# A change to a kernel

A Trainium2 kernel in raw Bass. Each change is traced through the code before it is run; then its result is given, and at the end why.

## The inputs

From the reference program:

~~~python
kernel_name = 'mk_adj_resnorm_d2_adj_r2_0e04cb'
~~~

The reference program's inputs, by name, type and shape:

~~~text
x: float32 [64, 128, 256]
adj: int32 [64, 128, 128]
L0_gnn_Wq: float32 [256, 256]
L0_gnn_Wk: float32 [256, 256]
L0_gnn_Wv: float32 [256, 256]
L0_gnn_Wo: float32 [256, 256]
L1_gnn_attn_w: float32 [3, 512]
L1_gnn_attn_b: float32 [3]
L1_gnn_W1: float32 [3, 256, 1024]
L1_gnn_b1: float32 [3, 1024]
L1_gnn_W2: float32 [3, 1024, 256]
L1_gnn_b2: float32 [3, 256]
L1_gnn_g1: float32 [3, 256]
L1_gnn_beta1: float32 [3, 256]
L1_gnn_g2: float32 [3, 256]
L1_gnn_beta2: float32 [3, 256]
~~~

## The kernel

This version passes the check below. Parts that the changes do not touch are left out, as marked.

~~~python
from contextlib import ExitStack
import concourse.bass as bass
from concourse import mybir
F32 = mybir.dt.float32
F32R = mybir.dt.float32r
I32 = mybir.dt.int32
ALU = mybir.AluOpType
ACT = mybir.ActivationFunctionType
P = 128
GROUP = 4
EPS = 1e-5
MASKED = -1e30
FFB = [0, 1, 2, 0, 1, 2, 0, 1]
START = 1
# ... lines 15 to 21 left out
def gnn_kernel(nc, x_in, xT_in, adj, Wq, Wk, Wv, Wo, attn_w, attn_b, W1, b1c, W2, b2, g1, g1c, beta1, beta1c, g2, beta2, out):
    B, N, D = x_in.shape
    L, _, F = W1.shape
# ... lines 25 to 28 left out
    NG = B // GROUP
    TOK = GROUP * N
    T = L * NG
    SCALE = 1.0 / float(DK) ** 0.5
    assert N == P and KT == 2 and TOK == 512 and FT == 8 and NG % 2 == 0
    hist = nc.dram_tensor("hist", [T + NG, GROUP, N, D], F32).ap()
    mask_hist = nc.dram_tensor("mask_hist", [NG, GROUP, N, N], F32).ap()
    x_g = x_in.rearrange("(t j) p d -> t j p d", j=GROUP)
    adj_g = adj.rearrange("(t j) p m -> t j p m", j=GROUP)
    out_g = out.rearrange("(t j) p d -> t j p d", j=GROUP)
    def layer_of(t):
        l = t >> (NG.bit_length() - 1)
        return l if isinstance(l, int) else nc.s_assert_within(
            l, 0, L - 1, skip_runtime_bounds_check_because="t is a step, below L * NG")
    def block_of(dram, t):
        return dram[bass.ds(t, 1)].rearrange("o j p d -> p (o j) d")
    with ExitStack() as whole:
        def tensor_maker(ctx, stage=""):
            return lambda name, shape, dt=F32: ctx.enter_context(nc.sbuf_tensor(stage + name, shape, dt))
        def sem_maker(ctx):
            return lambda *names: [ctx.enter_context(nc.semaphore(n)) for n in names]
        sb, sems = tensor_maker(whole), sem_maker(whole)
        ps = whole.enter_context(nc.psum_tensor("ps", [P, 8, 512], F32))
        ident = sb("ident", [P, P])
        b1_cols = sb("b1_cols", [P, L, FT])
        g1_cols = sb("g1_cols", [P, L, KT])
        beta1_cols = sb("beta1_cols", [P, L, KT])
        affine = sb("affine", [P, L, 5, D])
        b2_rows = sb("b2_rows", [P, L, D])
        half_neg = sb("half_neg", [P, GROUP])
        eps = sb("eps", [P, GROUP])
# ... lines 60 to 62 left out
        mv = [sb(f"mv{i}", [P, GROUP, 2]) for i in range(2)]
        inv = sb("inv", [P, 4, GROUP])
        xo = [sb(f"xo{i}", [P, GROUP, D]) for i in range(2)]
# ... lines 66 to 70 left out
        g_ld = sems("g_ld_even", "g_ld_odd")
        m_ld = sems("m_ld_even", "m_ld_odd")
        mask1_st = sems("mask1_st_even", "mask1_st_odd")
        mv_out, ln_chain, ln_out = sems("mv_out", "ln_chain", "ln_out")
        ident_set, const_ld, w_ld, aff_set = sems("ident_set", "const_ld", "w_ld", "aff_set")
        stored = sems("stored_even", "stored_odd")
# ... lines 77 to 80 left out
        def load_step(e, t, par, half):
            e.wait_ge(stored[par], START + 16 * (half + 1))
            e.dma_start(gx[par][:, :, 0:D], block_of(hist, t)).then_inc(g_ld[par], 16)
# ... lines 84 to 87 left out
            e.dma_start(gmask[par][:], block_of(mask_hist, t & (NG - 1))).then_inc(m_ld[par], 16)
# ... lines 89 to 91 left out
        def hold_dve(e, sem, value):
            e.wait_ge(sem, value)
            n = holds["dve"] = holds["dve"] + 1
            e.memset(fence_dve[:, n:n + 1], 0.0)
        def hold_pool(e, sem, value):
            e.wait_ge(sem, value)
            n = holds["pool"] = holds["pool"] + 1
            e.tensor_tensor(fence_pool[:, n:n + 1], half_neg[:, 0:1], half_neg[:, 0:1], ALU.add)
        def layernorm_on_pool(e, chain, n0, stats, inv, y, dest, done=None):
            e.tensor_tensor(inv[:, 0, :], stats[:, :, 1], eps[:], ALU.add).then_inc(chain, 1)
            e.tensor_scalar(inv[:, 1, :], stats[:, :, 0], -1.0, None, ALU.mult).then_inc(chain, 1)
            e.wait_ge(chain, n0 + 1)
            e.tensor_tensor(inv[:, 2, :], inv[:, 0, :], half_neg[:], ALU.pow).then_inc(chain, 1)
            e.wait_ge(chain, n0 + 3)
            e.tensor_tensor(inv[:, 3, :], inv[:, 1, :], inv[:, 2, :], ALU.mult).then_inc(chain, 1)
            hold_pool(e, chain, n0 + 4)
            for j in range(GROUP):
                last = e.tensor_scalar(dest[:, j, :], y[:, j, 0:D], inv[:, 2, j:j + 1], inv[:, 3, j:j + 1],
                                       ALU.mult, ALU.add)
            last.then_inc(chain if done is None else done, 1)
        def ln_group(e, t, par):
            e.wait_ge(mv_out, t + 1)
            layernorm_on_pool(e, ln_chain, 4 * t, mv[par], inv, y[par], xo[par], ln_out)
            e.wait_ge(ln_out, START + t + 1)
        with ExitStack() as ctx:
# ... lines 117 to 140 left out
            wa_ld = sems("wqk_ld", "wvo_ld")
            wa_split, xT_ld = sems("wa_split", "xT_ld")
            x_ld = sems("x_ld_even", "x_ld_odd")
            (masks_made, xT_hi_out, xT_lo_out, proj_made, proj_out, s_made, scored, exped,
             pT_made, pT_out_b, pT_out_a, pv_made, den_inv, rden_out, rdenT_made, rdenT_out, att_out,
             attT_hi_out, attT_lo_out, wo_made, y_out, bn_out, eye_made, eye_added) = sems(
# ... lines 147 to 154 left out
            def steps(e, body, first=0):
                with e.Fori(first, NG // 2 - 1) as q:
                    for par in range(2):
                        body(q, par, True, True)
                body(NG // 2 - 1, 0, True, False)
                body(NG // 2 - 1, 1, False, False)
# ... lines 161 to 169 left out
            def _(e):
                def load(t, par):
                    e.dma_start(xl[par][:], block_of(x_g, t)).then_inc(x_ld[par], 16)
                    e.dma_start(adjl[par][:], block_of(adj_g, t)).then_inc(x_ld[par], 16)
# ... lines 174 to 176 left out
                for sem in stored + mask1_st:
                    e.sem_inc(sem, START)
                def on_all(c):
                    return c.rearrange("(o l) d -> o l d", o=1).to_broadcast([P, L, D])
                def load_constants():
                    for n, c in ((0, g1), (1, beta1), (3, g2), (4, beta2)):
                        e.dma_start(affine[:, :, n, :], on_all(c)).then_inc(const_ld, 16)
# ... lines 184 to 189 left out
                e.dma_start(adjl[0][:], block_of(adj_g, 0)).then_inc(x_ld[0], 16)
                e.dma_start(xl[0][:], block_of(x_g, 0)).then_inc(x_ld[0], 16)
# ... lines 192 to 199 left out
                def body(q, par, more, xT_more=True):
                    t = 2 * q + par
                    e.wait_ge(masks_made, 2 * (t + 1))
                    e.dma_start(block_of(mask_hist, t), mask1[par][:]).then_inc(mask1_st[par], 16)
# ... lines 204 to 206 left out
                    if more:
                        e.wait_ge(y_out, START + GROUP * (t + 1))
                        load(t + 2, par)
                    if not isinstance(t, int) or t < NG - 1:
                        e.wait_ge(ln_out, START + t + 1)
                        e.dma_start(block_of(hist, t), xo[par][:]).then_inc(stored[par], 16)
                with e.Fori(0, NG // 2 - 2) as q:
                    for par in range(2):
                        body(q, par, True)
                body(NG // 2 - 2, 0, True)
                body(NG // 2 - 2, 1, True, False)
                for t in range(2):
                    e.wait_ge(mask1_st[t], START + 16)
                    load_step(e, t, t, 0)
                body(NG // 2 - 1, 0, False, False)
                body(NG // 2 - 1, 1, False, False)
                for par in range(2):
                    e.wait_ge(mask1_st[par], START + 16 * (NG // 2))
            @block.gpsimd
            def _(e):
# ... lines 227 to 230 left out
                e.memset(eps[:], EPS)
                e.memset(half_neg[:], -0.5).then_inc(eye_made, 1)
                e.sem_inc(ln_out, START)
                e.wait_ge(eye_made, 2)
                e.wait_ge(ident_set, 1)
                def score_mask(q1, par):
                    hold_pool(e, x_ld[par], 32 * (q1 + 1))
                    for j in range(GROUP):
                        ins = e.tensor_scalar(mask[par][:, j, :], adjl[par][:, j, :], 0.0, -MASKED, ALU.is_equal, ALU.mult)
                    ins.then_inc(masks_made, 1)
                def link_mask(q1, par, t1):
                    for j in range(GROUP):
                        ins = e.tensor_scalar(adj_f[:, j, :], adjl[par][:, j, :], 1.0, None, ALU.mult)
                    ins.then_inc(eye_added, 1)
                    e.wait_ge(eye_added, 2 * t1 + 1)
                    for j in range(GROUP):
                        ins = e.tensor_tensor(eye_sum[:, j, :], adj_f[:, j, :], ident[:], ALU.add)
                    ins.then_inc(eye_added, 1)
                    hold_pool(e, eye_added, 2 * t1 + 2)
                    hold_pool(e, mask1_st[par], START + 16 * q1)
                    for j in range(GROUP):
                        ins = e.tensor_scalar(mask1[par][:, j, :], eye_sum[:, j, :], 0.0, MASKED, ALU.is_le, ALU.mult)
                    ins.then_inc(masks_made, 1)
                PARTS = [(k, slice(n * TOK // 2, (n + 1) * TOK // 2)) for k in range(KT) for n in range(2)]
                def split_xT(t1, par):
                    hold_pool(e, xT_ld, 16 * (t1 + 1))
                    if not isinstance(t1, int) or t1 >= 2:
# ... lines 258 to 263 left out
                    for k, half in PARTS:
                        ins = e.tensor_tensor(lo[:, k, half], xT_raw[:, k, half], hi[:, k, half].bitcast(F32), ALU.subtract)
# ... lines 266 to 270 left out
                def body(q, par, a1, a2):
# ... lines 272 to 280 left out
                    if isinstance(t, int) and t == NG - 1:
                        e.wait_ge(const_ld, 16 * 8)
                        e.tensor_tensor(affine[:, :, 2, :], affine[:, :, 1, :], b2_rows[:], ALU.add).then_inc(aff_set, 1)
                        return
                    e.wait_ge(stored[par], START + 16 * q)
# ... lines 286 to 288 left out
            def _(e):
                e.wait_ge(ident_set, 1)
                def project(t1, par, n, parts=(0, 1)):
# ... lines 292 to 295 left out
                    if 0 in parts and (n >= 2 or not isinstance(t1, int) or t1):
# ... lines 297 to 322 left out
                def output_product(i, has2):
                    if has2:
                        e.wait_ge(scored, i + 3)
                    e.wait_ge(y_out, START + i)
# ... lines 327 to 330 left out
                def body(q, par, a1, a2, before=True):
                    t = 2 * q + par
                    for j, i, has1, (has2, t2, par2, j2) in graphs(q, par, a1):
                        e.wait_ge(exped, 2 * i + 1)
                        e.wait_ge(rdenT_out, START + i)
# ... lines 336 to 340 left out
                        e.wait_ge(att_out, START + i)
# ... lines 342 to 359 left out
                        if has2:
                            e.wait_ge(scored, i + 2)
                            e.wait_ge(y_out, START + i)
# ... lines 363 to 379 left out
            def _(e):
                e.sem_inc(rdenT_out, START)
# ... lines 382 to 415 left out
            def _(e):
                e.sem_inc(y_out, START)
                e.sem_inc(att_out, START)
                def split_weights(n):
                    pair = slice(2 * n, 2 * n + 2)
                    e.wait_ge(wa_ld[n], 32)
                    if n == 0:
                        e.tensor_scalar(w_hi[:, 0], w_raw[:, 0], -SCALE, None, ALU.mult)
                        e.tensor_copy(w_hi[:, 1], w_raw[:, 1]).then_inc(wa_split, 1)
                        e.wait_ge(wa_split, 1)
                        e.scalar_tensor_tensor(out=w_lo[:, 0], in0=w_raw[:, 0], scalar=-SCALE, in1=w_hi[:, 0].bitcast(F32),
                                               op0=ALU.mult, op1=ALU.subtract)
                        e.tensor_tensor(w_lo[:, 1], w_raw[:, 1], w_hi[:, 1].bitcast(F32), ALU.subtract).then_inc(wa_split, 1)
# ... lines 429 to 431 left out
                    e.tensor_tensor(w_lo[:, pair], w_raw[:, pair], w_hi[:, pair].bitcast(F32), ALU.subtract).then_inc(wa_split, 1)
                def masked_scores(i, t_, par, j):
                    if j == 0:
                        e.wait_ge(masks_made, 2 * t_ + 1)
                    hold_dve(e, s_made, i + 1)
                    for h in range(NH):
                        r, c = h % 4, h // 4
                        ins = e.tensor_tensor_reduce(out=probs[j % 2][:, h, :], in0=S[:, r, c * N:(c + 1) * N],
                                                     in1=mask[par][:, j, :], scale=1.0, scalar=-LOWEST,
                                                     op0=ALU.add, op1=ALU.min, accum_out=neg_peak[j % 2][:, h:h + 1])
                    ins.then_inc(scored, 1)
                def statistics(i, par, j):
                    e.wait_ge(y_out, START + i + 1)
                    e.bn_stats(stats[:, j, :], y[par][:, j, :]).then_inc(bn_out, 1)
                    if j == GROUP - 1:
                        hold_dve(e, bn_out, i + 1)
                        for n in range(GROUP):
                            ins = e.bn_aggr(mv[par][:, n, :], stats[:, n, :])
                        ins.then_inc(mv_out, 1)
                def residual(q, i, par, j, before):
                    if j == 0:
                        if before:
                            e.wait_ge(ln_out, START + 2 * q + par - 1)
                        e.wait_ge(x_ld[par], 32 * (q + 1))
                    e.wait_ge(wo_made, i + 1)
                    e.tensor_tensor(y[par][:, j, :], WO, xl[par][:, j, :], ALU.add).then_inc(y_out, 1)
                def body(q, par, a1, a2, before=True):
                    t = 2 * q + par
                    for j, i, _, (has2, t2, par2, j2) in graphs(q, par, a1):
# ... lines 461 to 473 left out
                        e.wait_ge(rdenT_out, START + i + 1)
                        e.wait_ge(pv_made, i + 1)
                        e.scalar_tensor_tensor(out=att[:].rearrange("p k n -> p (k n)"), in0=PB[0][:, 0:D], scalar=0.0,
                                               in1=rdenT[:].rearrange("p k n -> p (k n)"), op0=ALU.max, op1=ALU.mult).then_inc(att_out, 1)
                        e.wait_ge(att_out, START + i + 1)
                        e.tensor_copy(attT[0][:], att[:]).then_inc(attT_hi_out, 1)
                        e.wait_ge(attT_hi_out, i + 1)
                        e.tensor_tensor(attT[1][:], att[:], attT[0][:].bitcast(F32), ALU.subtract).then_inc(attT_lo_out, 1)
# ... lines 482 to 490 left out
                residual(NG // 2 - 1, B - 1, 1, GROUP - 1, True)
                statistics(B - 1, 1, GROUP - 1)
        with ExitStack() as ctx:
            sb = tensor_maker(ctx, "gnn_")
            W = [sb("w1_hi", [P, KT, F], F32R), sb("w1_lo", [P, KT, F], F32R)]
            V = [[sb(f"w2_hi{i}", [P, FT, D], F32R), sb(f"w2_lo{i}", [P, FT, D], F32R)] for i in range(2)]
            x, mask = gx, gmask
            warm = sb("warm", [P, 2])
            junk = sb("junk", [P, GROUP, 2, D])
            s_i = sb("s_i", [P, GROUP])
            s_j = sb("s_j", [P, GROUP])
            u = sb("u", [P, GROUP, N])
            top = sb("top", [P, GROUP])
            small = sb("small", [P, 4, GROUP])
            e1 = sb("e1", [P, GROUP, N])
            pT = sb("pT", [P, GROUP, N])
            rden = sb("grden", [P, GROUP])
            y1 = sb("res1", [P, GROUP, D])
            y2 = sb("res2", [P, GROUP, D])
            norm = sb("norm", [P, GROUP, D])
            n1 = sb("n1", [P, GROUP, D])
            hb = [sb(f"hb{i}", [P, GROUP, D]) for i in range(2)]
            hT = [sb("hT_hi", [P, KT, TOK], F32R), sb("hT_lo", [P, KT, TOK], F32R)]
            g = [sb("g_hi", [P, FT, TOK], F32R), sb("g_lo", [P, FT, TOK], F32R)]
            st1 = sb("st1", [P, GROUP, 6])
            st2 = sb("st2", [P, GROUP, 6])
            mv1 = sb("mv1", [P, GROUP, 2])
            mv2 = sb("mv2", [P, GROUP, 2])
            fin = [sb(f"fin{i}", [P, GROUP, D]) for i in range(2)]
            st3 = sb("st3", [P, GROUP, 6])
# ... lines 521 to 527 stand in the diff
            (w1_hi_set, w1_split, w2_hi_set, w2_split, x_ones, ff1_made, gelu_out, g_lo_out, pT_made, pT_out, agg_made, aij_out, sjT_made,
             u_out, bias_step, bias_out, exp_out, p_out, recip_out, y1_out, bn1_out, mv1_out, ln1, n1_out, hb_out,
             hT_made, hT_hi_out, hT_lo_out, ff2_made, y2_out, bn2_out, mv2_out, ln2, norm2_out, x_out) = sems(
                *("g_" + n for n in (
                    "w1_hi_set", "w1_split", "w2_hi_set", "w2_split", "x_ones", "ff1_made", "gelu_out", "g_lo_out", "pT_made", "pT_out",
                    "agg_made", "aij_out", "sjT_made", "u_out", "bias_step", "bias_out", "exp_out", "p_out",
                    "recip_out", "y1_out", "bn1_out", "mv1_out", "ln1", "n1_out", "hb_out", "hT_made", "hT_hi_out",
                    "hT_lo_out", "ff2_made", "y2_out", "bn2_out", "mv2_out", "ln2", "norm2_out", "x_out")))
            FF1 = [ps[:, i, :] for i in range(3)]
            FF2 = [ps[:, 3, 0:D], ps[:, 4, 0:D]]
            AGG = [ps[:, 5, :], ps[:, 6, :]]
            TB = ps[:, 7, :]
            shift, z = [TB[:, GROUP * i:GROUP * (i + 1)] for i in range(2)]
# ... lines 541 to 546 stand in the diff
                    with e.Fori(l * pairs, (l + 1) * pairs - peel_layer_end) as q:
                        for par in range(2):
                            body(q, par, 3, l, 0, 0)
                    if peel_layer_end:
                        for par in range(2):
                            body((l + 1) * pairs - 1, par, 3, l, 1 + par, 0)
                first = (L - 1) * pairs
                if peel_last_layer:
                    for par in range(2):
                        body(first, par, 3, L - 1, 0, 1 + par)
                with e.Fori(first + peel_last_layer, L * pairs - 2) as q:
                    for par in range(2):
                        body(q, par, 3, L - 1, 0, 3 if peel_last_layer else 0)
                for t in range(T - 4, T):
                    body(t // 2, t % 2, T - 1 - t, L - 1, 0, 3)
            def ahead(q, par, d):
                return 2 * q + (par + d), (par + d) % 2, q + (par + d) // 2
            block = ctx.enter_context(nc.Block())
            @block.sync
            def _(e):
                def load_fin(t, par):
                    e.dma_start(fin[par][:], block_of(hist, t - FIRST)).then_inc(fin_ld[par], 16)
                def load_ahead(q, par):
                    _, _, h1 = ahead(q, par, 1)
                    t3, p3, h3 = ahead(q, par, 3)
                    e.wait_ge(y1_out, GROUP * (2 * q + par + 2))
                    load_step(e, t3, p3, h3)
                def store_x(q, par):
                    t = 2 * q + par
                    e.wait_ge(x_out, t + 1)
                    e.dma_start(block_of(hist, t + NG), xo[par][:]).then_inc(stored[par], 16)
                def store_out(q, par):
                    t = 2 * q + par
                    n = t - FIRST
# ... lines 581 to 587 stand in the diff
                e.dma_start(block_of(hist, NG - 1), xo[1][:]).then_inc(stored[1], 16)
                for t in range(2):
                    e.dma_start(fin[t][:], block_of(hist, t)).then_inc(fin_ld[t], 16)
                e.wait_ge(y1_out, GROUP)
                load_step(e, 2, 0, 1)
                pairs = NG // 2
                def pair_of_steps(q):
                    load_ahead(q, 1)
                    store_x(q, 0)
                    load_ahead(q + 1, 0)
                    store_x(q, 1)
                load_ahead(0, 0)
                with e.Fori(0, L - 1) as l:
                    pair_of_steps(l * pairs)
                    e.wait_ge(w1_split, 2 * (l + 1))
                    load_w1(e, l + 1)
                    pair_of_steps(l * pairs + 1)
                    e.wait_ge(w2_split, l + 1)
                    load_w2(e, l + 1)
                    with e.Fori(2, pairs) as p:
                        pair_of_steps(l * pairs + p)
                first = (L - 1) * pairs
                load_ahead(first, 1)
                with e.Fori(first + 1, L * pairs - 2) as q:
                    for par in range(2):
# ... lines 613 to 623 stand in the diff
                    e.memset(x[par][:, :, D:XW], 1.0).then_inc(x_ones, 1)
                e.wait_ge(stored[1], START + 16 * (NG // 2 - 1))
                ln_group(e, NG - 1, 1)
                e.sem_inc(norm2_out, START)
                e.sem_inc(fin_out, START)
                e.sem_inc(norm3_out, START)
                e.wait_ge(aff_set, 1)
                def row(l, n):
                    return affine[:, bass.ds(l, 1), n, :].rearrange("p o d -> p (o d)")
                def ln_attention(t1, par1):
                    l = layer_of(t1)
                    if not isinstance(t1, int):
                        e.wait_ge(hT_made, 2 * t1)
                    e.wait_ge(mv1_out, t1 + 1)
                    layernorm_on_pool(e, ln1, 5 * t1, mv1, inv, y1, n1, n1_out)
                    e.wait_ge(n1_out, t1 + 1)
                    for j in range(GROUP):
                        ins = e.tensor_tensor(hb[par1][:, j, :], n1[:, j, :], row(l, 0), ALU.mult)
                    ins.then_inc(ln1, 1)
                    e.wait_ge(ln1, 5 * t1 + 5)
                    for j in range(GROUP):
                        ins = e.tensor_tensor(hb[par1][:, j, :], hb[par1][:, j, :], row(l, 2), ALU.add)
                    ins.then_inc(hb_out, 1)
                    e.wait_ge(hb_out, t1 + 1)
                def ln_ffn(t, par, half, last_layer):
                    l = layer_of(t)
                    e.wait_ge(mv2_out, t + 1)
                    layernorm_on_pool(e, ln2, 5 * t, mv2, inv, y2, norm, norm2_out)
                    e.wait_ge(norm2_out, START + t + 1)
                    for j in range(GROUP):
                        ins = e.tensor_tensor(norm[:, j, :], norm[:, j, :], row(l, 3), ALU.mult)
                    ins.then_inc(ln2, 1)
                    e.wait_ge(ln2, 5 * t + 5)
                    e.wait_ge(stored[par], START + 16 * (T // 2 if last_layer else half + NG // 2))
                    for j in range(GROUP):
                        ins = e.tensor_tensor(xo[par][:, j, :], norm[:, j, :], row(l, 4), ALU.add)
                    ins.then_inc(x_out, 1)
                    e.wait_ge(x_out, t + 1)
                def first_w2_lo():
                    hi, lo = V[0]
                    e.wait_ge(w2_hi_set, 1)
                    for m in range(FT):
                        ins = e.tensor_tensor(lo[:, m, :], w2_raw[:, m, :], hi[:, m, :].bitcast(F32), ALU.subtract)
                    ins.then_inc(w2_split, 1)
                def final_sum(t, par, half):
                    e.wait_ge(fin_ld[par], 16 * (half - FIRST // 2 + 1))
                    for j in range(GROUP):
                        ins = e.tensor_tensor(fin[par][:, j, :], fin[par][:, j, :], xo[par][:, j, :], ALU.add)
                    ins.then_inc(fin_sum, 1)
                def final_factors(t1, par1, reused):
                    n = t1 - FIRST
                    e.wait_ge(mv3_out, n + 1)
                    e.tensor_tensor(inv3[:, 0, :], mv3[:, :, 1], eps[:], ALU.add).then_inc(ln3, 1)
                    if reused:
                        e.wait_ge(fin_out, START + n - 1)
                    e.wait_ge(ln3, 3 * n + 1)
                    e.tensor_tensor(affine3[par1][:, 0, :], inv3[:, 0, :], half_neg[:], ALU.pow).then_inc(ln3, 1)
# ... lines 681 to 700 stand in the diff
                    e.wait_ge(p_out, t1 + 1)
                    for j in range(GROUP):
                        mm = e.transpose(TB[:, j * N:(j + 1) * N], e1[:, j, :], ident[:])
                    mm.then_inc(pT_made, 1)
                def aggregate(t1, par1, j):
                    if j == 0:
                        e.wait_ge(pT_out, t1 + 1)
                    if j >= 2:
                        e.wait_ge(y1_out, GROUP * t1 + j - 1)
                    e.matmul(AGG[j % 2][:, 0:XW], pT[:, j, :], x[par1][:, j, :], start=True, stop=True).then_inc(agg_made, 1)
                def spread_sj(t2):
                    e.wait_ge(aij_out, t2 + 1)
                    e.wait_ge(pT_out, t2 - 1)
                    for j in range(GROUP):
                        mm = e.transpose(TB[:, j * N:(j + 1) * N], s_j[:, j:j + 1].to_broadcast([P, N]), ident[:])
                    mm.then_inc(sjT_made, 1)
                def transpose_h(t1):
                    e.wait_ge(n1_out, t1 + 1)
                    for k in range(KT):
                        for j in range(GROUP):
                            mm = e.transpose(HT[k][:, j * N:(j + 1) * N], n1[:, j, k * P:(k + 1) * P], ident[:])
                        mm.then_inc(hT_made, 1)
                def ffn2(t, j, more, layer):
                    W2 = V[layer % 2]
                    e.wait_ge(y2_out, START + GROUP * t + (j - 1 if j >= 2 else 0))
                    terms = [(m, a, b) for m in range(FT) for a, b in ((0, 0), (0, 1), (1, 0))]
                    for n, (m, a, b) in enumerate(terms):
                        if j == 2 and m == FT // 2 and (a, b) == (0, 0) and more >= 1:
                            if more >= 2:
# ... lines 730 to 736 left out
                def body(q, par, more, layer, last_pair, final):
# ... lines 738 to 741 left out
                    if more >= 1:
                        probs_T(t1)
                    e.wait_ge(w1_split, 2 * (layer + 1))
                    for m in range(FT):
# ... lines 746 to 749 left out
                        if more >= 1:
                            for j in {0: (0, 1), 3: (2,), 4: (3,)}.get(m, ()):
                                aggregate(t1, p1, j)
                        if more >= 2 and m == 5:
                            spread_sj(t + 2)
                    e.wait_ge(w2_split, layer + 1)
                    for j in range(GROUP):
                        ffn2(t, j, more, layer)
# ... lines 758 to 773 left out
            def _(e):
# ... lines 775 to 783 left out
                def gelu_table(n):
                    e.activation(warm[:, n:n + 1], half_neg[:, 0:1], ACT.Gelu)
# ... lines 786 to 792 left out
                def final_norm(t0, par):
                    e.wait_ge(norm3_out, START + t0 - FIRST + 1)
                    for j in range(GROUP):
                        ins = e.activation(fin[par][:, j, :], fin[par][:, j, :], ACT.Identity,
                                           bias=affine3[par][:, 1, j:j + 1], scale=affine3[par][:, 0, j:j + 1])
                    ins.then_inc(fin_out, 1)
# ... lines 799 to 805 left out
                def body(q, par, more, layer, last_pair, final):
                    t = 2 * q + par
                    l = layer_of(t)
                    if par == 0:
                        gelu_table(0)
                    if more >= 1:
                        copy_pT(t + 1)
                    for m in range(FT):
                        e.wait_ge(ff1_made, 8 * t + m + 1)
                        bias = b1_cols[:, bass.ds(l, 1), m]
                        e.activation(g[0][:, m, :], FF1[FFB[m]], ACT.Gelu, bias=bias)
                        e.activation(FF1[FFB[m]], FF1[FFB[m]], ACT.Gelu, bias=bias).then_inc(gelu_out, 1)
                    if more >= 2:
                        exps(t + 2)
                    if final == 3:
                        final_norm(t - 2, par)
                    if last_pair == 1:
                        split_w2_hi(layer + 1)
                    if last_pair == 2:
                        split_w1_hi(layer + 1)
                    if more >= 1:
                        hT_hi(t + 1)
                        if par == 0:
                            gelu_table(1)
                split_w1_hi(0)
                split_w2_hi(0)
                exps(0)
                copy_pT(0)
                exps(1)
# ... lines 835 to 841 stand in the diff
                    if j == 0:
                        e.wait_ge(g_ld[par2], 32 * (half2 + 1))
                        if not isinstance(t2, int) or t2:
                            e.wait_ge(sjT_made, t2)
                    for n, s in ((0, s_i), (1, s_j)):
                        ins = e.tensor_tensor_reduce(out=junk[:, j, n, :], in0=x[par2][:, j, 0:D], in1=aw[par2][:, n, :],
                                                     scale=1.0, scalar=0.0, op0=ALU.mult, op1=ALU.add,
                                                     accum_out=s[:, j:j + 1])
                    if j == GROUP - 1:
                        ins.then_inc(aij_out, 1)
                def masked_sums(t2, par2, half2):
                    e.wait_ge(m_ld[par2], 32 * (half2 + 1))
                    hold_dve(e, sjT_made, t2 + 1)
                    for j in range(GROUP):
                        ins = e.tensor_tensor_reduce(out=u[:, j, :], in0=TB[:, j * N:(j + 1) * N], in1=mask[par2][:, j, :],
                                                     scale=1.0, scalar=LOWEST, op0=ALU.add, op1=ALU.max,
                                                     accum_out=top[:, j:j + 1])
                    ins.then_inc(u_out, 1)
                def attention_shifts(t2, par2):
                    e.wait_ge(aij_out, t2 + 1)
                    e.wait_ge(u_out, t2 + 1)
                    e.tensor_scalar(shift, s_i[:], ab[par2][:, 0:1], None, ALU.add).then_inc(bias_step, 1)
                    e.wait_ge(bias_step, 3 * t2 + 1)
                    e.tensor_tensor(z, shift, top[:], ALU.add)
                    e.tensor_tensor(small[:, 0, :], shift, top[:], ALU.add).then_inc(bias_step, 1)
                    e.wait_ge(bias_step, 3 * t2 + 2)
                    e.scalar_tensor_tensor(out=small[:, 1, :], in0=z, scalar=0.2, in1=small[:, 0, :],
                                           op0=ALU.mult, op1=ALU.max).then_inc(bias_step, 1)
                    e.wait_ge(bias_step, 3 * t2 + 3)
                    e.tensor_tensor(small[:, 2, :], shift, small[:, 1, :], ALU.subtract)
                    e.scalar_tensor_tensor(out=small[:, 3, :], in0=shift, scalar=0.2, in1=small[:, 1, :],
                                           op0=ALU.mult, op1=ALU.subtract).then_inc(bias_out, 1)
# ... lines 874 to 877 left out
                def residual1(t1, par1, j):
# ... lines 879 to 883 left out
                    e.scalar_tensor_tensor(out=y1[:, j, :], in0=bank[:, 0:D], scalar=rden[:, j:j + 1],
                                           in1=x[par1][:, j, 0:D], op0=ALU.mult, op1=ALU.add).then_inc(y1_out, 1)
                def stats1(t1, j):
                    e.wait_ge(y1_out, GROUP * t1 + j + 1)
                    e.bn_stats(st1[:, j, :], y1[:, j, :]).then_inc(bn1_out, 1)
                def mean_variance1(t1):
                    hold_dve(e, bn1_out, GROUP * (t1 + 1))
                    for j in range(GROUP):
                        ins = e.bn_aggr(mv1[:, j, :], st1[:, j, :])
                    ins.then_inc(mv1_out, 1)
                def residual2(t, par, j):
                    n = GROUP * t + j
                    if j == 0:
                        e.wait_ge(hb_out, t + 1)
                        e.wait_ge(norm2_out, START + t)
                    e.wait_ge(ff2_made, n + 1)
                    e.tensor_tensor(y2[:, j, :], FF2[j % 2], hb[par][:, j, :], ALU.add).then_inc(y2_out, 1)
                def stats2(t, j):
                    e.wait_ge(y2_out, START + GROUP * t + j + 1)
                    e.bn_stats(st2[:, j, :], y2[:, j, :]).then_inc(bn2_out, 1)
                def gelu_lo(t, m):
                    e.wait_ge(gelu_out, 8 * t + m + 1)
                    e.tensor_tensor(g[1][:, m, :], FF1[FFB[m]], g[0][:, m, :].bitcast(F32), ALU.subtract).then_inc(g_lo_out, 1)
                def hT_lo(t1):
                    for k in range(KT):
                        e.wait_ge(hT_hi_out, 2 * t1 + k + 1)
                        e.tensor_tensor(hT[1][:, k, :], HT[k], hT[0][:, k, :].bitcast(F32), ALU.subtract).then_inc(hT_lo_out, 1)
                def final_statistics(q, par):
                    t1, p1, _ = ahead(q, par, -1)
                    n = t1 - FIRST
                    e.wait_ge(fin_sum, n + 1)
                    for j in range(GROUP):
                        ins = e.bn_stats(st3[:, j, :], fin[p1][:, j, :])
                    ins.then_inc(bn3_out, 1)
                    e.wait_ge(norm3_out, START + n)
                    hold_dve(e, bn3_out, n + 1)
# ... lines 920 to 925 stand in the diff
                    for m in range(0, FT, 2):
                        ins = e.tensor_tensor(lo[:, m:m + 2, :], w2_raw[:, m:m + 2, :], hi[:, m:m + 2, :].bitcast(F32),
                                              ALU.subtract)
                    ins.then_inc(w2_split, 1)
                def split_w1_lo(l, k):
                    e.wait_ge(w1_hi_set, KT * l + k + 1)
                    e.tensor_tensor(W[1][:, k, :], w1_raw[:, k, :], W[0][:, k, :].bitcast(F32), ALU.subtract).then_inc(w1_split, 1)
                def body(q, par, more, layer, last_pair, final):
                    t = 2 * q + par
# ... lines 935 to 940 stand in the diff
                            e.wait_ge(n1_out, t1)
                        if more >= 1 and m < GROUP:
                            residual1(t1, p1, m)
                        if more >= 1 and 1 <= m <= GROUP:
                            stats1(t1, m - 1)
                        if more >= 1 and m == GROUP:
                            mean_variance1(t1)
                        if more >= 2 and m == 5:
# ... lines 949 to 954 stand in the diff
                    if more >= 3 and final < 2:
                        attention_sums(t3, p3, h3, 0)
                        attention_sums(t3, p3, h3, 1)
                    if more >= 2:
                        probs_max(t2)
                    residual2(t, par, 1)
                    if more >= 3 and final >= 2:
                        attention_sums(t3, p3, h3, 0)
                        attention_sums(t3, p3, h3, 1)
                    if last_pair == 1:
                        split_w2_lo(layer + 1)
                    if last_pair == 2:
                        split_w1_lo(layer + 1, 0)
                        split_w1_lo(layer + 1, 1)
                    residual2(t, par, 2)
                    if more >= 1:
                        hT_lo(t1)
                    if more >= 3:
                        attention_sums(t3, p3, h3, 2)
                        attention_sums(t3, p3, h3, 3)
                    for j in range(3):
                        stats2(t, j)
                    residual2(t, par, 3)
                    stats2(t, 3)
                    hold_dve(e, bn2_out, GROUP * (t + 1))
                    for j in range(GROUP):
                        ins = e.bn_aggr(mv2[:, j, :], st2[:, j, :])
                    ins.then_inc(mv2_out, 1)
                e.sem_inc(y2_out, START)
                for j in range(GROUP):
                    attention_sums(0, 0, 0, j)
                masked_sums(0, 0, 0)
                attention_shifts(0, 0)
                probs_max(0)
                split_w1_lo(0, 0)
                split_w1_lo(0, 1)
                for j in range(GROUP):
                    residual1(0, 0, j)
                    stats1(0, j)
                mean_variance1(0)
                for j in range(GROUP):
                    attention_sums(1, 1, 0, j)
                masked_sums(1, 1, 0)
                attention_shifts(1, 1)
                probs_max(1)
                hT_lo(0)
# ... lines 1001 to 1007 stand in the diff
    from concourse.bass_utils import run_bass_kernel_spmd
    nc = bacc.Bacc("TRN2", target_bir_lowering=False, num_devices=1)
    names = ["x", "adj", "L0_gnn_Wq", "L0_gnn_Wk", "L0_gnn_Wv", "L0_gnn_Wo", "L1_gnn_attn_w", "L1_gnn_attn_b",
             "L1_gnn_W1", "L1_gnn_b1", "L1_gnn_W2", "L1_gnn_b2", "L1_gnn_g1", "L1_gnn_beta1", "L1_gnn_g2",
             "L1_gnn_beta2"]
    arrays, args = {}, []
    def columns(c):
        c = np.asarray(c)
        return c.reshape(c.shape[0], -1, P).transpose(2, 0, 1).reshape(P, -1)
    x = np.asarray(inputs["x"])
    B, N, D = x.shape
    laid = dict(inputs)
    laid["xT"] = (x.reshape(B // GROUP, GROUP, N, D // P, P).transpose(0, 4, 3, 1, 2)
                  .reshape(B // GROUP, P, D // P * GROUP * N))
    names.insert(1, "xT")
    for name, after in (("g1", "L1_gnn_g1"), ("beta1", "L1_gnn_beta1")):
        laid[name + "c"] = columns(inputs[after])
        names.insert(names.index(after) + 1, name + "c")
    laid["b1c"] = columns(inputs["L1_gnn_b1"])
    names[names.index("L1_gnn_b1")] = "b1c"
    for name in names:
        a = np.ascontiguousarray(laid[name])
        arrays[f"in_{name}"] = a
        args.append(nc.dram_tensor(f"in_{name}", a.shape, mybir.dt.from_np(a.dtype), kind="ExternalInput").ap())
    out = nc.dram_tensor("out", arrays["in_x"].shape, F32, kind="ExternalOutput").ap()
# ... lines 1033 to 1035 left out
~~~

## The check

Each version is built for the chip and then run in the instruction-level simulator with its race detector on. The run must end, and the outputs must be finite and agree with the reference within bounds. A version can fail by a data race, a semaphore race, a deadlock, NaN or inf, wrong values, a read of memory that it has not written, or a refusal by the build. The simulator fills memory that was never written with NaN and refuses most reads of bytes that still belong to an earlier tile.

## Change 1, to the kernel above

~~~diff
--- before.py
+++ after.py
@@ -521,7 +521,11 @@
             mv3 = sb("mv3", [P, GROUP, 2])
             inv3 = sb("inv3", [P, 2, GROUP])
             affine3 = [sb(f"affine3_{i}", [P, 2, GROUP]) for i in range(2)]
+            inv_last = sb("inv_last", [P, 4, GROUP])
             fin_ld = sems("fin_ld_even", "fin_ld_odd")
+            skip_ld, skip_set, mv2_last, var_set, rstd2_last, u_last, sum_last, mv3_last, rstd3_last, out_last = sems(
+                "skip_ld", "skip_set", "mv2_last", "var_set", "rstd2_last", "u_last", "sum_last", "mv3_last",
+                "rstd3_last", "out_last")
             out_stored = sems("out_stored_even", "out_stored_odd")
             fin_sum, bn3_out, mv3_out, ln3, norm3_out, fin_out = sems(
                 "fin_sum", "bn3_out", "mv3_out", "ln3", "norm3_out", "fin_out")
@@ -541,6 +545,7 @@
             e2 = TB
             HT = [TB, AGG[0]]
             FIRST = (L - 1) * NG
+            skip, last_out = x[T % 2], xo[(T - 1) % 2]
             def steps(e, body, peel_layer_end=False, peel_last_layer=False):
                 pairs = NG // 2
                 for l in range(L - 1):
@@ -581,7 +586,7 @@
                     half = q - FIRST // 2
                     e.wait_ge(fin_out, START + n + 1)
                     e.dma_start(block_of(out_g, n), fin[par][:]).then_inc(out_stored[par], 16)
-                    if not isinstance(q, int) or t + 2 < T:
+                    if not isinstance(q, int) or t + 2 < T - 1:
                         e.wait_ge(out_stored[par], 16 * (half + 1))
                         load_fin(t + 2, par)
                 e.wait_ge(ln_out, START + NG)
@@ -613,11 +618,18 @@
                         load_ahead(q, par)
                         store_out(q - 1, par)
                 load_ahead(L * pairs - 2, 0)
-                for t in range(T - 6, T):
+                for t in range(T - 6, T - 1):
                     store_out(t // 2, t % 2)
+                    if t == T - 5:
+                        e.wait_ge(y1_out, GROUP * (T - 1))
+                        e.dma_start(skip[:, :, 0:D], block_of(hist, NG - 1)).then_inc(skip_ld, 16)
+                for j in range(GROUP):
+                    e.wait_ge(out_last, j + 1)
+                    e.dma_start(block_of(out_g, NG - 1)[:, j, :], last_out[:, j, :]).then_inc(out_stored[1], 16)
                 for par in range(2):
                     e.wait_ge(stored[par], START + 16 * T // 2)
-                    e.wait_ge(out_stored[par], 16 * NG // 2)
+                e.wait_ge(out_stored[0], 16 * NG // 2)
+                e.wait_ge(out_stored[1], 16 * (NG // 2 - 1 + GROUP))
             @block.gpsimd
             def _(e):
                 for par in range(2):
@@ -681,20 +693,32 @@
                     e.tensor_scalar(inv3[:, 1, :], mv3[:, :, 0], -1.0, None, ALU.mult).then_inc(ln3, 1)
                     e.wait_ge(ln3, 3 * n + 3)
                     e.tensor_tensor(affine3[par1][:, 1, :], inv3[:, 1, :], affine3[par1][:, 0, :], ALU.mult).then_inc(norm3_out, 1)
+                def last_rstd(mv, made, n, j, done):
+                    e.wait_ge(made, j + 1)
+                    e.tensor_tensor(inv_last[:, n, j:j + 1], mv[:, j, 1:2], eps[:, 0:1], ALU.add).then_inc(var_set, 1)
+                    e.wait_ge(var_set, 2 * j + n // 2 + 1)
+                    e.tensor_tensor(inv_last[:, n + 1, j:j + 1], inv_last[:, n, j:j + 1], half_neg[:, 0:1], ALU.pow).then_inc(done, 1)
                 def body(q, par, more, layer, last_pair, final):
                     if more >= 1:
                         t1, p1, _ = ahead(q, par, 1)
                         ln_attention(t1, p1)
                     if final >= 2:
                         t1, p1, _ = ahead(q, par, -1)
+                        if more == 0:
+                            last_rstd(mv2, mv2_last, 0, 0, rstd2_last)
                         final_factors(t1, p1, final == 3)
+                    if more == 0:
+                        for j in range(GROUP):
+                            if j:
+                                last_rstd(mv2, mv2_last, 0, j, rstd2_last)
+                            last_rstd(mv3, mv3_last, 2, j, rstd3_last)
+                        return
                     ln_ffn(2 * q + par, par, q, final >= 1)
                     if final >= 1:
                         final_sum(2 * q + par, par, q)
                 first_w2_lo()
                 ln_attention(0, 0)
                 steps(e, body, peel_layer_end=True, peel_last_layer=True)
-                final_factors(T - 1, 1, True)
             @block.tensor
             def _(e):
                 def probs_T(t1):
@@ -835,7 +859,6 @@
                 hT_hi(0)
                 steps(e, body, peel_layer_end=True, peel_last_layer=True)
                 final_norm(T - 2, 0)
-                final_norm(T - 1, 1)
             @block.vector
             def _(e):
                 def attention_sums(t2, par2, half2, j):
@@ -920,6 +943,45 @@
                     for j in range(GROUP):
                         ins = e.bn_aggr(mv3[:, j, :], st3[:, j, :])
                     ins.then_inc(mv3_out, 1)
+                def last_skip():
+                    e.wait_ge(skip_ld, 16)
+                    for j in range(GROUP):
+                        ins = e.tensor_tensor(skip[:, j, 0:D], skip[:, j, 0:D], affine[:, L - 1, 4, :], ALU.add)
+                    ins.then_inc(skip_set, 1)
+                def last_scaled(t, par, j):
+                    residual2(t, par, j)
+                    stats2(t, j)
+                    hold_dve(e, bn2_out, GROUP * t + j + 1)
+                    e.bn_aggr(mv2[:, j, :], st2[:, j, :]).then_inc(mv2_last, 1)
+                    e.wait_ge(mv2_last, j + 1)
+                    e.scalar_tensor_tensor(out=y1[:, j, :], in0=y2[:, j, :], scalar=mv2[:, j, 0:1],
+                                           in1=affine[:, L - 1, 3, :], op0=ALU.subtract, op1=ALU.mult).then_inc(u_last, 1)
+                def last_sum(j):
+                    if j == 0:
+                        e.wait_ge(skip_set, 1)
+                    e.wait_ge(u_last, j + 1)
+                    e.wait_ge(rstd2_last, j + 1)
+                    e.scalar_tensor_tensor(out=last_out[:, j, :], in0=y1[:, j, :], scalar=inv_last[:, 1, j:j + 1],
+                                           in1=skip[:, j, 0:D], op0=ALU.mult, op1=ALU.add).then_inc(sum_last, 1)
+                    e.wait_ge(sum_last, j + 1)
+                    e.bn_stats(st3[:, j, :], last_out[:, j, :]).then_inc(bn3_out, 1)
+                    hold_dve(e, bn3_out, NG - 1 + j + 1)
+                    e.bn_aggr(mv3[:, j, :], st3[:, j, :]).then_inc(mv3_last, 1)
+                def last_norm(j):
+                    e.wait_ge(mv3_last, j + 1)
+                    e.wait_ge(rstd3_last, j + 1)
+                    e.tensor_scalar(last_out[:, j, :], last_out[:, j, :], mv3[:, j, 0:1], inv_last[:, 3, j:j + 1],
+                                    ALU.subtract, ALU.mult).then_inc(out_last, 1)
+                def last_outputs(t, q, par):
+                    last_scaled(t, par, 0)
+                    final_statistics(q, par)
+                    e.wait_ge(norm3_out, START + NG - 1)
+                    last_sum(0)
+                    for j in range(1, GROUP):
+                        last_scaled(t, par, j)
+                        last_norm(j - 1)
+                        last_sum(j)
+                    last_norm(GROUP - 1)
                 def split_w2_lo(l):
                     hi, lo = V[l % 2]
                     e.wait_ge(w2_hi_set, l + 1)
@@ -935,6 +997,8 @@
                     t1, p1, _ = ahead(q, par, 1)
                     t2, p2, h2 = ahead(q, par, 2)
                     t3, p3, h3 = ahead(q, par, 3)
+                    if more == 0:
+                        last_skip()
                     for m in range(FT):
                         gelu_lo(t, m)
                         if more >= 1 and m == 0:
@@ -949,6 +1013,9 @@
                             masked_sums(t2, p2, h2)
                         if more >= 2 and m == 6:
                             attention_shifts(t2, p2)
+                    if more == 0:
+                        last_outputs(t, q, par)
+                        return
                     residual2(t, par, 0)
                     if final >= 2:
                         final_statistics(q, par)
@@ -1001,7 +1068,6 @@
                 for j in range(GROUP):
                     attention_sums(2, 0, 1, j)
                 steps(e, body, peel_layer_end=True, peel_last_layer=True)
-                final_statistics(T // 2, 0)
 def kernel(**inputs):
     import numpy as np
     import concourse.bacc as bacc
~~~

### Trace

1. Hunks in order.
 - Allocations: SBUF `inv_last` [P,4,GROUP] and ten semaphores.
 - Aliases `skip = x[T % 2]` and `last_out = xo[(T-1) % 2]`. NG is even, so T is even: `skip` is gx[0] and `last_out` is xo[1].
 - Sync: `load_fin` for T-1 is dropped, a DMA from hist block NG-1 into `skip` is added, the last output goes out as four DMAs, and the closing waits change.
 - Pool: `last_rstd` is added. The last body skips `ln_ffn`/`final_sum`, and `final_factors(T-1)` is removed.
 - Scalar: `final_norm(T-1,1)` is removed.
 - Vector: `last_skip`, `last_scaled`, `last_sum`, `last_norm`, `last_outputs` are added. The last body returns early, and the trailing `final_statistics` is removed.

2. Space and semaphores. `inv_last` costs 64 bytes per partition. The second stage names 35 semaphores in its large list plus a few dozen elsewhere; ten more stay well below the 256 per core given by the Trainium skill.

3. Is the skip DMA free to overwrite gx[0]? Its last user is step T-2: `attention_sums`, the aggregation matmul, and `residual1(T-2)`. The DMA follows `e.wait_ge(y1_out, GROUP * (T - 1))`, exactly the count after `residual1(T-2, 0, 3)`. That instruction reads PSUM produced by the aggregate matmuls, so the PE reads came earlier (its wait lines, 879 to 883, are left out). Loads into gx[0] for step T would need `load_ahead` beyond T-1; the last one printed, `load_ahead(L * pairs - 2, 0)`, reaches t3 = T-1, parity 1. No later load hits gx[0]. The ones column sits at D:XW and is untouched.

4. Is the source correct? The dropped `load_fin(T-1)` read `block_of(hist, T-1-FIRST)`, which is block NG-1. The same block is read now. It was stored through stored[1], which earlier step loads waited for.

5. Can the sync queue stall the machine? In `range(T-6, T-1)`, at t = T-5: `store_out(T-5)` needs `final_norm(T-5)`, issued by Scalar in body T-3, then `load_fin(T-3)` goes out. Next comes the y1_out wait, met in Vector body T-3, whose `final_statistics(T-4)` needs the fin load made after `store_out(T-6)`. That is earlier in the queue. `store_out(T-4)` loads T-2 because T-2 < T-1. `store_out(T-3)` tests T-1 < T-1 and loads nothing. `last_skip` at the head of Vector body T-1 waits for a DMA whose prerequisites all lie in bodies T-3 and before. No cycle.

6. Vector, j = 0 of the last step. `residual2` waits `hb_out >= T` and `norm2_out >= START + T-1`. The first means Pool finished `layernorm_on_pool` of T-1, so y1 may be rewritten by `out=y1[:, j, :]`. The second means Pool finished `ln_ffn` factors of T-2, so mv2 and y2 may be rewritten. bn2_out stands at GROUP*(T-1) before; `stats2` makes it GROUP*(T-1)+1, matching `GROUP * t + j + 1`. The `[P,1]` operand mv2 is guarded by `e.wait_ge(mv2_last, j + 1)`, which answers the stale-scalar warning of the Trainium skill.

7. `final_statistics(q, par)` then handles `ahead(...,-1)` = T-2, n = NG-2: fin_sum >= NG-1 comes from Pool body T-2, and norm3_out >= START+NG-2 from `final_factors(T-3)` there. It raises bn3_out to NG-1 and mv3_out to NG-1. Pool's last body has already run `last_rstd(...,0,0,...)` on mv2_last = 1, then `final_factors(T-2)` raises norm3_out to START+NG-1. Vector waits for precisely that before `last_sum(0)`, so mv3 is no longer read when bn_aggr overwrites it.

8. Is xo[1] free for `last_out`? Pool's `final_sum(T-3)` read it. The fin_sum >= NG-1 wait of step 7 counts `final_sum(T-2)`, later in Pool program order. Each core may run ahead of others, but an instruction completes only when all eight are done, and each core takes instructions in order; T-3's read is therefore over. Stores from xo[1] were awaited in `ln_ffn` by `START + 16 * (T // 2 ...)`. The last Pool body no longer writes xo[1].

9. Handshake, by hand. var_set: (n=0,j=0) gives 1, (2,0) gives 2, (0,1) gives 3, (2,1) gives 4, and so on to 8; the waits `2 * j + n // 2 + 1` are 1, 2, 3, 4 to 8. Vector order is scaled0, sum0, scaled1, norm0, sum1, scaled2, norm1, sum2, scaled3, norm2, sum3, norm3. Pool order is r2(0), factors, r3(0), r2(1), r3(1), r2(2), r3(2), r2(3), r3(3). r3(0) needs sum0; r2(1) needs scaled1; norm0 needs r3(0); sum1 needs r2(1); r3(1) needs sum1. The last, norm3, needs r3(3), which needs sum3. Each need precedes its user, so no deadlock.

10. PE in the last step: ffn2 j=2 waits y2_out for residual2(0), j=3 for residual2(1). Residual2(1) now comes after sum0, which depends only on Pool and the skip load, not on j=3. The banks are still released after the read.

11. Operands. bn3_out in `last_sum` reaches NG-1+j+1 as awaited. The in-place `tensor_scalar` on last_out follows sum_last and mv3_last; both scalars are fp32. affine rows 3 and 4 were loaded under const_ld, awaited by Pool (`16 * 8`) before aff_set, and Vector sits behind later Pool semaphores. All new vector operands are SBUF from partition 0; Pool touches only SBUF.

12. Arithmetic. Before: normalised y2 times row 3 plus row 4, plus hist, then normalised. After: (y2 - mean)*row3, times rstd2, plus (hist + row4), then (v - mean3)*rstd3. This is equal up to rounding; `inv_last` rows 1 and 3 hold the -0.5 powers that those lines read.

13. Output counts. out_stored[1] gets NG//2-1 stores for odd n up to NG-3, plus GROUP: `16 * (NG // 2 - 1 + GROUP)` is the full total, so sharing cannot satisfy it early. out_stored[0] reaches 16*NG//2. Each part DMA follows `out_last >= j+1`, the final write of that slice. Scalar still runs `final_norm(T-3)` in the last body and `final_norm(T-2)` after, giving fin_out START+NG-1 for `store_out(T-2)`. Removed increments (x_out, mv2_out, norm2_out, fin_sum and fin_out for T-1) have no printed waiter left.

14. hold_dve columns. Eight holds are added, and the bn2 hold and the trailing final_statistics hold are gone: six more columns of `fence_dve`. Its width is in lines left out, so nothing printed shows an overflow. This remains the one open exposure.

15. Weighing: no fault found. The riskiest access is `last_out` over xo[1] and mv3 while Pool may still read them; fin_sum in `final_statistics` and `e.wait_ge(norm3_out, START + NG - 1)` close it. The forecast is a pass, with a small allowance for the unseen fence width.

Verdict before the run: it passes the check (chance of passing: 85 in 100).

### Result

The version passed the check. It also gave the right result on a Trainium2 chip.

## Why change 1 passed

A near version deadlocked:

~~~text
DeadlockException: Deadlock detected!
simulate(): machine quiescent with 6 timeline(s) still parked — deadlock:
  The program has branches, so an instruction said to be still to come may never run.
  Core 0: PL is stuck at I-4829 (TensorTensor, kernel.py:688): mv3_out (Sem161) is 15 and must be >= 16. Everything found on this core that adds to it has run; DVE I-10352 (BNStatsAggregate, kernel.py:945) is the last in program order.
  Core 0: PE is stuck at I-10434 (EventSemaphore, just after kernel.py:759): barrier_Pool_Activation_PE_DVE_SP_release (Sem97) is 0 and must be >= 1. PL I-10441 (EventSemaphore) would add 4, but comes 8 instructions after I-4829, where PL is stuck.
[cut]
~~~

From that version to this one:

~~~diff
--- before.py
+++ after.py
@@ -720,5 +720,4 @@
                 ln_attention(0, 0)
                 steps(e, body, peel_layer_end=True, peel_last_layer=True)
-                final_factors(T - 1, 1, True)
             @block.tensor
             def _(e):
~~~

The removal is safe because it is complete across engines. The change drops the trailing `final_statistics(T // 2, 0)` from Vector, so `mv3_out` ends at NG-1. On Pool, `final_factors` waits `e.wait_ge(mv3_out, n + 1)`. For T-1 that means NG, so the trailing `final_factors(T - 1, 1, True)` has to go as well. The consumer `final_norm(T - 1, 1)` goes too, and `last_rstd`, `last_sum` and `last_norm` take over through `mv3_last`, `rstd3_last` and `out_last`.

The near version kept that one Pool call. Its message reads `mv3_out (Sem161) is 15 and must be >= 16`, with every increment found already run, which gives NG = 16. Pool therefore never reached the closing barrier, where PE was parked. Before the change, the trailing `final_statistics` supplied the sixteenth increment.

The rule comes from the code and the message: a `wait_ge` passes only once the increments made to its semaphore add up to its value. The remaining wait on the last pair, `e.wait_ge(norm3_out, START + NG - 1)`, is met by `final_factors(T-2)`. The run and the chip both passed.

The trace in hindsight. The forecast was right. Steps 7 and 9 decide it: `mv3_out` and `norm3_out` counted to NG-1 and START+NG-1, and the Vector and Pool chains interleaved without a cycle. Step 13 looks for waiters of dropped increments but leaves out `mv3_out`, the one the near version hung on; step 7 gives its final count without tying it to the deleted `final_factors(T - 1, 1, True)`. Step 3 leans on left-out lines for the aggregate wait, and step 14 on the unprinted `fence_dve` width. The pass settles the doubt over that width and shows no hang in the queue order of step 5.

To carry over. When a peeled last step loses its producer on one engine, compute the semaphore's new final count and check every remaining call on the other engines that waits for the old one, including calls placed after the loop.
